# A change to a kernel

A Trainium2 kernel in raw Bass. Each change is traced through the code before it is run; then its result is given, and at the end why.

## The inputs

The reference program's inputs, by name, type and shape:

~~~text
r_dense_features: float32 [512, 128]
ids: int32 [512, 26]
tbl_0: float32 [1000, 128]
tbl_1: float32 [12500, 128]
tbl_2: float32 [1000, 128]
tbl_3: float32 [12500, 128]
tbl_4: float32 [1000, 128]
tbl_5: float32 [1250, 128]
tbl_6: float32 [12500, 128]
tbl_7: float32 [12500, 128]
tbl_8: float32 [125000, 128]
tbl_9: float32 [12500, 128]
tbl_10: float32 [12500, 128]
tbl_11: float32 [12500, 128]
tbl_12: float32 [1250, 128]
tbl_13: float32 [1000, 128]
tbl_14: float32 [1250, 128]
tbl_15: float32 [12500, 128]
tbl_16: float32 [1000, 128]
tbl_17: float32 [1000, 128]
tbl_18: float32 [12500, 128]
tbl_19: float32 [1250, 128]
tbl_20: float32 [1000, 128]
tbl_21: float32 [1000, 128]
tbl_22: float32 [1000, 128]
tbl_23: float32 [1000, 128]
tbl_24: float32 [1000, 128]
tbl_25: float32 [1000, 128]
W_top1: float32 [607, 512]
b_top1: float32 [512]
W_top2: float32 [512, 256]
b_top2: float32 [256]
W_top3: float32 [256, 1]
~~~

## The kernel

This version passes the check below. Lines that stand in the diff are not repeated here, as marked.

~~~python
from contextlib import ExitStack
import concourse.bass as bass
from concourse import mybir
B = 512
D = 128
VOCAB = [1000, 12500, 1000, 12500, 1000, 1250, 12500, 12500, 125000, 12500, 12500, 12500, 1250, 1000,
         1250, 12500, 1000, 1000, 12500, 1250, 1000, 1000, 1000, 1000, 1000, 1000]
NT = len(VOCAB)
F = NT + 1
P = 128
T = B // P
QS = 32
SLOTS = P // 4
# ... lines 14 to 43 stand in the diff
    ITEMS += [("hot", _i)] + AFTER_HOT[_i]
ITEMS += [("group", _t, _g) for _t in range(1, T) for _g in range(NG)]
BANKS, _turned = [], 0
# ... lines 47 to 61 stand in the diff
    return ITEMS.index(("hot", i)) + 1
def zs_done(t, c):
    if t < T - 1:
        return len(WHOLE) * (t + 1)
    return len(WHOLE) * t + PIECES_READ[c]
def pair_rows():
    rows = []
    for f in range(F):
        for k in range(1, SHIFTS + 1):
# ... lines 71 to 77 stand in the diff
    with ExitStack() as ctx:
        def sb(name, shape, dt=fp32):
            return ctx.enter_context(nc.sbuf_tensor(name, shape, dt))
        def pb(name, shape):
            return ctx.enter_context(nc.psum_tensor(name, shape, fp32))
        def sem(name):
# ... lines 84 to 100 stand in the diff
        idle = sb("idle", [P, 512], bf16)
        zs = sb("zs", [P, ZROWS * QS])
        flat = sb("flat", [P, PAIRS])
        pairs = sb("pairs", [KP, PC, P])
# ... lines 105 to 134 stand in the diff
        s_lo = sem("s_lo")
        s_onehot = sem("s_onehot")
        s_tr = sem("s_tr")
        s_act = sem("s_act")
        s_dve = sem("s_dve")
        s_gram = sem("s_gram")
        s_zs = sem("s_zs")
        s_flat = sem("s_flat")
        s_pt = sem("s_pt")
        s_pairs = sem("s_pairs")
        s_pairs_dve = sem("s_pairs_dve")
        s_l1 = sem("s_l1")
# ... lines 147 to 195 stand in the diff
            kind, *which = ITEMS[n]
# ... lines 197 to 236 stand in the diff
                    copy_here(item)
# ... lines 238 to 245 stand in the diff
                    z = bass.AP(z.tensor, z.offset + shift + c * PF * (QS + 1), [z.ap[0], [QS + 1, (end - c) * PF], [shift, SHIFTS]])
                    act.wait_ge(s_zs, zs_done(t, end - 1))
                    if t:
                        act.wait_ge(s_pt, t)
# ... lines 250 to 262 stand in the diff
                else:
# ... lines 264 to 303 stand in the diff
                if i:
# ... lines 305 to 322 stand in the diff
                    without_first(i, 1)
                    compare(i, range(HR))
                for h, half in enumerate(HALVES):
                    dve.wait_ge(s_mid, 2 * i + h + 1)
# ... lines 327 to 372 stand in the diff
            def bank_free(n):
                if BANKS[n] in BANKS[:n]:
                    last = max(m for m in range(n) if BANKS[m] == BANKS[n])
# ... lines 376 to 388 stand in the diff
                        if k % (HR // 2) == 0:
# ... lines 390 to 396 stand in the diff
                pe.wait_ge(s_dense, 16)
                for t in range(T):
                    last = nc.tensor.transpose(p_tr[0][:, t * P : (t + 1) * P], dense_rows[:, t, :], eye)
                last.then_inc(s_tr, 1)
# ... lines 401 to 420 stand in the diff
            pe.wait_ge(s_small, 16)
            for i in range(HOT):
                pick_hot(i)
                for kind, *which in AFTER_HOT[i]:
                    if kind == "dense":
# ... lines 426 to 515 stand in the diff
    from concourse.bass_utils import run_bass_kernel_spmd as run
    nc = bacc.Bacc("TRN2", target_bir_lowering=False, num_devices=1)
    arrays = {}
    def given(name, a):
        a = np.ascontiguousarray(a)
        arrays[name] = a
        return nc.dram_tensor(name, a.shape, mybir.dt.from_np(a.dtype), kind="ExternalInput").ap()
    w1 = np.asarray(inputs["W_top1"])
# ... lines 524 to 531 stand in the diff
        given("hot_ids", np.asarray(inputs["ids"])[:, HOT_TABLES].T),
# ... lines 533 to 540 stand in the diff
~~~

## The check

Each version is built for the chip and then run in the instruction-level simulator with its race detector on. The run must end, and the outputs must be finite and agree with the reference within bounds. A version can fail by a data race, a semaphore race, a deadlock, NaN or inf, wrong values, a read of memory that it has not written, or a refusal by the build. The simulator fills memory that was never written with NaN and refuses most reads of bytes that still belong to an earlier tile. The race detector takes semaphore waits and drains, with what follows from them, as order. Queue order serves between TensorE's matmuls and transposes, except in the row-tile case below; on another engine it does not order a compute instruction's write after an earlier compute instruction's read, whatever the distance. It also counts as data races, when nothing orders them, two engines on one PSUM bank and 32-partition quadrant, reads included; two matmuls from different row tiles of one tiling mode into one bank and quadrant; and two Pool instructions in which different Q7 cores both read or both write the same 16 partitions, the cores being counted from each operand's start partition. A wait on an engine's compute instruction covers its earlier compute instructions. Most reads of SBUF or PSUM bytes last written under another tensor's name are refused, padding included.

## Change 1, to the kernel above

~~~diff
--- before.py
+++ after.py
@@ -14,30 +14,33 @@
 H1, H2 = 512, 256
 N1, N2 = H1 // P, H2 // P
 WARM = 12
-HOT_FROM = [0, 0, 0, 0, 0, 0, 0, 3]
-HOT = len(HOT_FROM)
+HOT = 9
 HOT_ROWS = min(VOCAB)
 HR = 8
 HP = HOT_ROWS // HR
 HALVES = [slice(0, HR // 2), slice(HR // 2, HR)]
+HA = HP // 16 * 16
+RAWS = 3
+LANDED = 32
 HOT_TABLES = [i for i in range(NT) if VOCAB[i] == HOT_ROWS][:HOT]
 TABLES = HOT_TABLES + [i for i in range(NT) if i not in HOT_TABLES]
 FEATURES = [0] + [1 + i for i in TABLES]
-NG = 6
-FIRST_GATHERED = [sum(t >= start for start in HOT_FROM) for t in range(T)]
-STARTS = [[first, first + 4, first + 8, first + 12, first + 16, NT - 1, NT] for first in FIRST_GATHERED]
-GROUPS = [[range(starts[g], starts[g + 1]) for g in range(NG)] for starts in STARTS]
+GATHERED = NT - HOT
+GROUPS = [range(a, min(a + 4, NT)) for a in range(HOT, NT, 4)]
+NG = len(GROUPS)
 SHIFTS = (F - 1) // 2
 ZROWS = F + SHIFTS
 PAIRS = F * SHIFTS
 PC = 3
 KP = PAIRS // PC
 PF = F // PC
+GRAM_PARTS = 8
+PART = SLOTS // GRAM_PARTS
 WHOLE = [(0, F, 0), (F, ZROWS, 0)]
 SECOND_END = 2 * PF + SHIFTS
 PIECES = [(0, PF, 0), (PF + 1, F, PF + 1), (F, SECOND_END, 0), (SECOND_END, ZROWS, SECOND_END - F)]
 PIECES_READ = [1, 3, 4]
-TURNS = [1, 2, 3, 3, 4, 5]
+TURNS = [1, 2, 4, 5, 6, 7]
 AFTER_HOT = [[("dense",)] * (_i == 0) + [("group", 0, _g) for _g in range(NG) if TURNS[_g] == _i] for _i in range(HOT)]
 ITEMS = []
 for _i in range(HOT):
@@ -47,15 +50,12 @@
 for _item in ITEMS:
     BANKS.append(2 + _item[1] % 2 if _item[0] == "hot" else _turned % 2)
     _turned += _item[0] != "hot"
-FILL = [[(0,), (1,), (2, 3), (4,), (), (), (5,)]] + [[(), (0,), (1, 2), (3,), (), (), (4, 5)]] * (T - 3)
-FILL += [[(), (0,), (1, 2), (), (3,), (4, 5), ()], [()] * 7]
-BY_VECTOR = [(), (2, 3, 5)] + [(1, 2, 5)] * (T - 2)
-EYE, HOT_ROW, W3, B1, B2 = 0, P, P + HR, P + HR + N2, P + HR + N2 + N1
-PACKED = B2 + N2
+BY_VECTOR = [(), (1, 3), (1, 3), (1, 3)]
+FILL = [[(0, 1), (2, 3), (4,), ()], [(), (0, 1, 2), (3, 4), ()], [(), (0, 1), (2,), (3, 4)]]
+EYE, HOT_ROW, B1 = 0, P, P + HR
+PACKED = B1 + N1
 def by_vector(item):
     return item[0] == "group" and item[2] in BY_VECTOR[item[1]]
-def hot_columns(i):
-    return slice(HOT_FROM[i] * P, B)
 def copies(n, vector):
     return sum(by_vector(x) == vector for x in ITEMS[: n + 1])
 def hot_done(i):
@@ -71,7 +71,7 @@
             lo, hi = sorted((FEATURES[f], FEATURES[(f + k) % F]))
             rows.append(D + lo * F - lo * (lo + 1) // 2 + hi - lo - 1)
     return rows
-def build(nc, dense, ids, hot_ids, tables, w1, w2, packed, out):
+def build(nc, dense, ids, hot_ids, tables, w1, w2, b2, w3, packed, out, ids_half):
     fp32, bf16, fp16, i32 = mybir.dt.float32, mybir.dt.bfloat16, mybir.dt.float16, mybir.dt.int32
     ALU = mybir.AluOpType
     ACT = mybir.ActivationFunctionType
@@ -84,17 +84,18 @@
             return ctx.enter_context(nc.semaphore(name))
         idx = sb("idx", [P, T, NT], i32)
         dense_rows = sb("dense_rows", [P, T, D])
-        rows = sb("rows", [P, T, NT - FIRST_GATHERED[0], D])
+        rows = sb("rows", [P, T, GATHERED, D])
         xt = sb("xt", [D, T, P, F])
+        xd = sb("xd", [D, T, P])
         small = sb("small", [P, PACKED])
         eye = small[:, EYE : EYE + P]
         hot_row = small[0:HP, HOT_ROW : HOT_ROW + HR]
-        w3s = small[:, W3 : W3 + N2]
         b1s = small[:, B1 : B1 + N1]
-        b2s = small[:, B2 : B2 + N2]
-        ids32 = [sb(f"ids32{i}", [HP, B], i32) for i in range(2)]
-        idb = [sb(f"idb{i}", [HP, B], fp16) for i in range(2)]
-        raw = [sb(f"raw{i}", [HP, HR, D]) for i in range(2)]
+        ids32 = sb("ids32", [P, B], i32)
+        ids_rows = sb("ids_rows", [HOT, B], i32)
+        ids16 = sb("ids16", [HOT, B], fp16)
+        idb = sb("idb", [P, HOT, B], fp16)
+        raw = [sb(f"raw{i}", [HP, HR, D]) for i in range(RAWS)]
         rest = sb("rest", [HP, HR, D])
         parts = [sb(f"parts{i}", [HP, 3, HR, D], bf16) for i in range(2)]
         onehot = [sb(f"onehot{i}", [HP, HR, B], bf16) for i in range(2)]
@@ -105,30 +106,39 @@
         w1s = sb("w1s", [P, 2 + PC, H1])
         w1d = sb("w1d", [P, H1])
         w2s = sb("w2s", [P, N1, H2])
+        ones = sb("ones", [1, P])
+        b2s = sb("b2s", [1, H2])
+        w3s = sb("w3s", [P, H2])
         h1 = sb("h1", [P, N1, P])
-        h2 = sb("h2", [P, N2, P])
-        y = sb("y", [1, B])
+        weighted = sb("weighted", [P, H2])
+        y = sb("y", [P, T])
         p_tr = [pb(f"p_tr{i}", [P, 512]) for i in range(2)]
         p_gram = pb("p_gram", [P, SLOTS * QS])
         p_pair = pb("p_pair", [P, 512])
         p_h1 = [pb(f"p_h1{i}", [P, 512]) for i in range(2)]
         p_h2 = pb("p_h2", [P, 512])
-        p_h2s = [p_h2[:, 0:P], p_pair[:, 3 * P : 4 * P]]
         p_items = p_tr + p_h1
         p_last_pairs = [p_pair, p_tr[0], p_tr[1]]
         s_ids = sem("s_ids")
-        s_hot_ids = [sem(f"s_hot_ids{i}") for i in range(2)]
+        s_first_ids = sem("s_first_ids")
+        s_ids_rows = sem("s_ids_rows")
+        s_ids16 = sem("s_ids16")
+        s_ids_half = sem("s_ids_half")
+        s_idb = [sem(f"s_idb{i}") for i in range(3)]
+        s_first_idb = sem("s_first_idb")
         s_dense = sem("s_dense")
         s_small = sem("s_small")
-        s_w1 = sem("s_w1")
+        s_w1d_in = sem("s_w1d_in")
+        s_w1p = sem("s_w1p")
         s_w2 = sem("s_w2")
-        s_raw = [sem(f"s_raw{i}") for i in range(2)]
+        s_w3 = sem("s_w3")
+        s_first_raw = [sem(f"s_first_raw{h}") for h in range(2)]
+        s_raw = [sem(f"s_raw{i}") for i in range(RAWS)]
         s_rows = [[sem(f"s_rows{t}_{g}") for g in range(NG)] for t in range(T)]
         s_idle = sem("s_idle")
+        s_ones = sem("s_ones")
         s_clear = sem("s_clear")
         s_w1d = sem("s_w1d")
-        s_idb0 = sem("s_idb0")
-        s_idb = sem("s_idb")
         s_hi = sem("s_hi")
         s_rest = sem("s_rest")
         s_mid = sem("s_mid")
@@ -147,49 +157,59 @@
         s_h1a = sem("s_h1a")
         s_h1b = sem("s_h1b")
         s_l2 = sem("s_l2")
-        s_h2a = sem("s_h2a")
-        s_h2b = sem("s_h2b")
-        s_l3 = sem("s_l3")
         s_y = sem("s_y")
         s_out = sem("s_out")
         block = ctx.enter_context(nc.Block())
+        def raw_landed(i):
+            return s_raw[i % RAWS], LANDED * (i // RAWS + (i % RAWS != 0))
         @block.sync
         def _(sp):
             def load_hot(i):
                 table = tables[HOT_TABLES[i]].rearrange("(p k) d -> p k d", k=HR)
-                sp.dma_start(raw[i % 2][:, :, :], table).then_inc(s_raw[i % 2], 16)
-            def load_ids(i):
-                sp.dma_start(ids32[i % 2][:, :], hot_ids[i : i + 1, :].to_broadcast([HP, B])).then_inc(s_hot_ids[i % 2], 16)
+                for part in (slice(0, HA), slice(HA, HP)):
+                    sp.dma_start(raw[i % RAWS][part, :, :], table[part, :, :]).then_inc(s_raw[i % RAWS], 16)
+            def spread_ids(a, b):
+                rows_of = bass.AP(ids_half.tensor, ids_half.offset + a * B, [[0, P], [B, b - a], [1, B]])
+                return sp.dma_start(idb[:, a:b, :], rows_of)
             sp.dma_start(idx[:, :, :], ids.rearrange("(t p) f -> p t f", p=P)).then_inc(s_ids, 16)
-            load_ids(0)
-            load_hot(0)
-            load_ids(1)
+            first = tables[HOT_TABLES[0]].rearrange("(p k) d -> p k d", k=HR)
+            for h, half in enumerate(HALVES):
+                for part in (slice(0, HA), slice(HA, HP)):
+                    sp.dma_start(raw[0][part, half, :], first[part, half, :]).then_inc(s_first_raw[h], 16)
+            sp.wait_ge(s_ids16, 1)
+            sp.dma_start(ids_half, ids16[:, :]).then_inc(s_ids_half, 16)
             load_hot(1)
+            sp.wait_ge(s_ids_half, 16)
+            spread_ids(1, 2).then_inc(s_idb[0], 16)
             sp.dma_start(dense_rows[:, :, :], dense.rearrange("(t p) d -> p t d", p=P)).then_inc(s_dense, 16)
-            for i in range(2, HOT):
-                if i == 2:
-                    sp.wait_ge(s_idb0, 1)
-                else:
-                    sp.wait_ge(s_idb, i - 2)
-                load_ids(i)
-                sp.wait_ge(s_hi, 2 * (i - 1))
-                sp.wait_ge(s_rest, 2 * (i - 1))
+            spread_ids(2, 4).then_inc(s_idb[1], 16)
+            load_hot(2)
+            spread_ids(4, HOT).then_inc(s_idb[2], 16)
+            w1_pairs = w1[2 * D :, :].rearrange("(c p) n -> p c n", p=KP)
+            w2_rows = w2.rearrange("(k p) n -> p k n", p=P)
+            for i in range(RAWS, HOT):
+                sp.wait_ge(s_hi, 2 * (i - RAWS + 1))
+                sp.wait_ge(s_rest, 2 * (i - RAWS + 1))
                 load_hot(i)
-                if i == 2:
-                    sp.dma_start(w1s[:, 0:2, :], w1[0 : 2 * D, :].rearrange("(k p) n -> p k n", p=D)).then_inc(s_w1, 16)
-                    sp.dma_start(w1s[0:KP, 2 : 2 + PC, :], w1[2 * D :, :].rearrange("(c p) n -> p c n", p=KP)).then_inc(s_w1, 16)
-                    sp.dma_start(w2s[:, :, :], w2.rearrange("(k p) n -> p k n", p=P)).then_inc(s_w2, 16)
-            sp.wait_ge(s_y, T)
-            sp.dma_start(out.rearrange("b o -> o b"), y[:, :]).then_inc(s_out, 16)
-            sp.wait_ge(s_out, 16)
+                if i == RAWS:
+                    sp.dma_start(w1s[:, 0:2, :], w1[0 : 2 * D, :].rearrange("(k p) n -> p k n", p=D)).then_inc(s_w1d_in, 16)
+                elif i <= RAWS + PC:
+                    c = i - RAWS - 1
+                    sp.dma_start(w1s[0:KP, 2 + c, :], w1_pairs[:, c, :]).then_inc(s_w1p, 16)
+                elif i == RAWS + PC + 1:
+                    sp.dma_start(w2s[:, :, :], w2_rows).then_inc(s_w2, 16)
+            for t in range(T):
+                sp.wait_ge(s_y, t + 1)
+                sp.dma_start(out[t * P : (t + 1) * P, :], y[:, t : t + 1]).then_inc(s_out, 16)
+            sp.wait_ge(s_out, 16 * T)
         @block.gpsimd
         def _(pool):
             pool.wait_ge(s_ids, 16)
             for t in range(T):
                 for g in range(NG):
-                    for j in GROUPS[t][g]:
+                    for j in GROUPS[g]:
                         pool.indirect_dma_start(
-                            rows[:, t, j - FIRST_GATHERED[0], :], None, tables[TABLES[j]],
+                            rows[:, t, j - HOT, :], None, tables[TABLES[j]],
                             bass.IndirectOffsetOnAxis(ap=idx[:, t, j : j + 1], axis=0),
                         ).then_inc(s_rows[t][g], 16)
         def copy_out(copy, n):
@@ -197,40 +217,43 @@
             bank = p_items[BANKS[n]]
             if kind == "group":
                 t, g = which
-                size, f = len(GROUPS[t][g]), 1 + GROUPS[t][g][0]
+                size, f = len(GROUPS[g]), 1 + GROUPS[g][0]
                 dst = xt[:, t, :, f : f + size].rearrange("d b f -> d f b")
                 return copy(dst, bank[:, 0 : size * P].rearrange("d (f b) -> d f b", f=size))
-            f, t0 = (1 + which[0], HOT_FROM[which[0]]) if which else (0, 0)
-            return copy(xt[:, t0:, :, f], bank[:, t0 * P :].rearrange("d (t b) -> d t b", b=P))
+            f = 1 + which[0] if which else 0
+            return copy(xt[:, :, :, f], bank[:, :].rearrange("d (t b) -> d t b", b=P))
         @block.scalar
         def _(act):
+            act.dma_start(ids_rows[:, :], hot_ids).then_inc(s_ids_rows, 16)
+            act.dma_start(ids32[:, :], hot_ids[0:1, :].to_broadcast([P, B])).then_inc(s_first_ids, 16)
             act.dma_start(small[:, :], packed).then_inc(s_small, 16)
             def copy_here(item):
                 n = ITEMS.index(item)
                 if not by_vector(item):
                     act.wait_ge(s_tr, n + 1)
+                    if item == ("dense",):
+                        nc.scalar.copy(xd[:, :, :], p_items[BANKS[n]][:, :].rearrange("d (t b) -> d t b", b=P))
                     copy_out(nc.scalar.copy, n).then_inc(s_act, 1)
-            def ids_out(i):
-                act.wait_ge(s_hot_ids[i % 2], 16 * (i // 2 + 1))
-                if i >= 2:
-                    act.wait_ge(s_onehot, HR * (i - 1))
-                nc.scalar.copy(idb[i % 2][:, hot_columns(i)], ids32[i % 2][:, hot_columns(i)]).then_inc(s_idb, 1)
             def first_part(i):
-                act.wait_ge(s_raw[i % 2], 16 * (i // 2 + 1))
+                if i:
+                    act.wait_ge(*raw_landed(i))
                 if i >= 2:
                     act.wait_ge(s_tr, hot_done(i - 2))
-                for half in HALVES:
-                    nc.scalar.copy(parts[i % 2][:, 0, half, :], raw[i % 2][:, half, :]).then_inc(s_hi, 1)
+                for h, half in enumerate(HALVES):
+                    if i == 0:
+                        act.wait_ge(s_first_raw[h], LANDED)
+                    nc.scalar.copy(parts[i % 2][:, 0, half, :], raw[i % RAWS][:, half, :]).then_inc(s_hi, 1)
             def second_part(i):
                 for h, half in enumerate(HALVES):
                     act.wait_ge(s_rest, 2 * i + h + 1)
                     nc.scalar.copy(parts[i % 2][:, 1, half, :], rest[:, half, :]).then_inc(s_mid, 1)
             first_part(0)
+            act.dma_start(w3s[:, :], w3.to_broadcast([P, H2])).then_inc(s_w3, 16)
+            act.dma_start(b2s[:, :], b2).then_inc(s_w3, 16)
             second_part(0)
             for i in range(HOT):
                 if i + 1 < HOT:
                     first_part(i + 1)
-                    ids_out(i + 1)
                     second_part(i + 1)
                 copy_here(("hot", i))
                 for item in AFTER_HOT[i]:
@@ -238,8 +261,9 @@
             act.wait_ge(s_small, 16)
             for t in range(T):
                 def fill(step):
-                    for g in FILL[t][step]:
-                        copy_here(("group", t + 1, g))
+                    if t < T - 1:
+                        for g in FILL[t][step]:
+                            copy_here(("group", t + 1, g))
                 def pick(c, end):
                     z = zs[:, :]
                     shift = 1 if t == T - 1 and c == 0 else QS
@@ -250,13 +274,13 @@
                     once = flat[:, c * KP : end * KP].rearrange("p (f k) -> p f k", k=SHIFTS)
                     nc.scalar.copy(once, z).then_inc(s_flat, 1)
                 fill(0)
-                fill(1)
                 if t < T - 1:
                     pick(0, PC)
-                    fill(2)
+                fill(1)
+                if t:
+                    act.wait_ge(s_l1, N1 * t)
+                if t < T - 1:
                     act.wait_ge(s_pt, t + 1)
-                    if t:
-                        act.wait_ge(s_l1, 2 * t)
                     for a, b in ((0, 1), (1, PC)):
                         turned = p_pair[0:KP, a * P : b * P].rearrange("p (c b) -> p c b", b=P)
                         nc.scalar.copy(pairs[:, a:b, :], turned).then_inc(s_pairs, 1)
@@ -264,40 +288,37 @@
                     def pairs_out(c):
                         act.wait_ge(s_pt, t + c + 1)
                         nc.scalar.copy(pairs[:, c, :], p_last_pairs[c][0:KP, 0:P]).then_inc(s_pairs, 1)
-                    act.wait_ge(s_l1, 2 * t)
                     pick(0, 1)
                     pairs_out(0)
                     pick(1, 2)
                     pick(2, 3)
                     pairs_out(2)
-                fill(3)
-                act.wait_ge(s_l1, 2 * t + 1)
-                if t:
-                    act.wait_ge(s_l2, 2 * t)
+                fill(2)
                 for n in range(N1 // 2):
+                    act.wait_ge(s_l1, N1 * t + n + 1)
+                    if t:
+                        act.wait_ge(s_l2, t)
                     nc.scalar.activation(h1[:, n, :], p_h1[0][:, n * P : (n + 1) * P], ACT.Relu,
                                          bias=b1s[:, n : n + 1]).then_inc(s_h1a, 1)
-                fill(4)
-                fill(5)
-                act.wait_ge(s_l2, 2 * t + 1)
-                if t:
-                    act.wait_ge(s_l3, t)
-                nc.scalar.activation(h2[:, 0, :], p_h2s[0], ACT.Relu, bias=b2s[:, 0:1]).then_inc(s_h2a, 1)
-                fill(6)
+                fill(3)
         @block.vector
         def _(dve):
             nc.vector.memset(idle[:, :], 0.0).then_inc(s_idle, 1)
+            nc.vector.memset(ones[:, :], 1.0).then_inc(s_ones, 1)
+            dve.wait_ge(s_ids_rows, 16)
+            nc.vector.tensor_copy(ids16[:, :], ids_rows[:, :]).then_inc(s_ids16, 1)
+            dve.wait_ge(s_first_ids, 16)
+            nc.vector.tensor_copy(idb[0:HP, 0, :], ids32[0:HP, :]).then_inc(s_first_idb, 1)
             dve.wait_ge(s_small, 16)
             def compare(i, ks):
-                if i:
-                    dve.wait_ge(s_idb, i)
-                else:
-                    dve.wait_ge(s_idb0, 1)
+                if i == 0:
+                    dve.wait_ge(s_first_idb, 1)
+                else:
+                    dve.wait_ge(s_idb[(i > 1) + (i > 3)], 16)
                 if i >= 2:
                     dve.wait_ge(s_tr, hot_done(i - 2))
-                cols = hot_columns(i)
                 for k in ks:
-                    nc.vector.tensor_scalar(onehot[i % 2][:, k, cols], idb[i % 2][:, cols], hot_row[:, k : k + 1], None,
+                    nc.vector.tensor_scalar(onehot[i % 2][:, k, :], idb[0:HP, i, :], hot_row[:, k : k + 1], None,
                                             ALU.is_equal).then_inc(s_onehot, 1)
             def without_first(i, h):
                 dve.wait_ge(s_hi, 2 * i + h + 1)
@@ -305,18 +326,17 @@
                     dve.wait_ge(s_mid, 2 * i)
                     dve.wait_ge(s_lo, 2 * i)
                 half = HALVES[h]
-                nc.vector.tensor_sub(rest[:, half, :], raw[i % 2][:, half, :], parts[i % 2][:, 0, half, :]).then_inc(s_rest, 1)
-            dve.wait_ge(s_hot_ids[0], 16)
-            nc.vector.tensor_copy(idb[0][:, :], ids32[0][:, :]).then_inc(s_idb0, 1)
+                nc.vector.tensor_sub(rest[:, half, :], raw[i % RAWS][:, half, :], parts[i % 2][:, 0, half, :]).then_inc(s_rest, 1)
             for i in range(HOT):
                 if i == HOT // 2:
                     nc.vector.memset(p_gram[:, :], 0.0).then_inc(s_clear, 1)
-                    dve.wait_ge(s_w1, 32)
+                if i == HOT - 2:
+                    dve.wait_ge(s_w1d_in, 16)
                     nc.vector.tensor_add(w1d[:, :], w1s[:, 0, :], w1s[:, 1, :]).then_inc(s_w1d, 1)
                 if i == 0:
-                    compare(i, range(HR - 2))
+                    compare(i, range(HR // 2))
                     without_first(i, 0)
-                    compare(i, range(HR - 2, HR))
+                    compare(i, range(HR // 2, HR))
                     without_first(i, 1)
                 else:
                     without_first(i, 0)
@@ -327,46 +347,45 @@
                     dve.wait_ge(s_rest, 2 * i + h + 1)
                     nc.vector.tensor_sub(parts[i % 2][:, 2, half, :], rest[:, half, :], parts[i % 2][:, 1, half, :]).then_inc(s_lo, 1)
             def results_out(t):
-                row = y[:, t * P : (t + 1) * P].rearrange("o (s q) -> o q s", q=4)
-                dve.wait_ge(s_l3, t + 1)
-                nc.vector.tensor_copy(row, p_h2[0:1, N2 * P : (N2 + 1) * P].rearrange("o (q s) -> o q s", q=4)).then_inc(s_y, 1)
+                dve.wait_ge(s_l2, t + 1)
+                nc.vector.scalar_tensor_tensor(weighted[:, :], p_h2[:, 0:H2], 0.0, w3s[:, :], ALU.max, ALU.mult,
+                                               accum_out=y[:, t : t + 1]).then_inc(s_y, 1)
             for t in range(T):
                 def fill(step):
-                    for g in FILL[t][step]:
-                        item = ("group", t + 1, g)
-                        n = ITEMS.index(item)
-                        if by_vector(item):
-                            dve.wait_ge(s_tr, n + 1)
-                            copy_out(nc.vector.tensor_copy, n).then_inc(s_dve, 1)
+                    if t < T - 1:
+                        for g in FILL[t][step]:
+                            item = ("group", t + 1, g)
+                            n = ITEMS.index(item)
+                            if by_vector(item):
+                                dve.wait_ge(s_tr, n + 1)
+                                copy_out(nc.vector.tensor_copy, n).then_inc(s_dve, 1)
                 z = zs[:, :].rearrange("p (g f) -> p g f", f=QS)
                 gram = p_gram[:, :].rearrange("p (s g) -> p g s", g=QS)
+                fill(0)
+                if t == T - 1:
+                    results_out(t - 1)
                 dve.wait_ge(s_gram, t + 1)
                 if t:
                     dve.wait_ge(s_flat, t)
                 for a, b, g in WHOLE if t < T - 1 else PIECES:
                     nc.vector.transpose(z[:, a:b, :], gram[:, g : g + b - a, :]).then_inc(s_zs, 1)
-                if t == T - 1:
+                if t == 0:
+                    dve.wait_ge(s_w3, 32)
+                elif t < T - 1:
+                    results_out(t - 1)
+                else:
                     dve.wait_ge(s_pt, t + 2)
-                    dve.wait_ge(s_l1, 2 * t)
+                    dve.wait_ge(s_l1, N1 * t)
                     nc.vector.tensor_copy(pairs[:, 1, :], p_last_pairs[1][0:KP, 0:P]).then_inc(s_pairs_dve, 1)
-                    results_out(t - 1)
-                for step in (0, 1, 2, 3):
-                    fill(step)
-                dve.wait_ge(s_l1, 2 * t + 2)
-                if t:
-                    dve.wait_ge(s_l2, 2 * t)
+                fill(1)
+                fill(2)
                 for n in range(N1 // 2, N1):
+                    dve.wait_ge(s_l1, N1 * t + n + 1)
+                    if t:
+                        dve.wait_ge(s_l2, t)
                     nc.vector.tensor_scalar(h1[:, n, :], p_h1[1][:, (n - 2) * P : (n - 1) * P], b1s[:, n : n + 1], 0.0,
                                             ALU.add, ALU.max).then_inc(s_h1b, 1)
-                fill(4)
-                fill(5)
-                dve.wait_ge(s_l2, 2 * t + 2)
-                if t:
-                    dve.wait_ge(s_l3, t)
-                nc.vector.tensor_scalar(h2[:, 1, :], p_h2s[1], b2s[:, 1:2], 0.0, ALU.add, ALU.max).then_inc(s_h2b, 1)
-                fill(6)
-                if t < T - 2:
-                    results_out(t)
+                fill(3)
             results_out(T - 1)
         @block.tensor
         def _(pe):
@@ -376,13 +395,12 @@
                     vector = by_vector(ITEMS[last])
                     pe.wait_ge(s_dve if vector else s_act, copies(last, vector))
             def features_copied(t):
-                n = max(ITEMS.index(("group", t, NG - 1)), *(ITEMS.index(("hot", i)) for i in range(HOT) if HOT_FROM[i] <= t))
+                n = max(ITEMS.index(("group", t, NG - 1)), ITEMS.index(("hot", HOT - 1)))
                 pe.wait_ge(s_act, copies(n, False))
                 if copies(n, True):
                     pe.wait_ge(s_dve, copies(n, True))
             def pick_hot(i):
                 n = ITEMS.index(("hot", i))
-                cols = hot_columns(i)
                 bank_free(n)
                 for j, made in enumerate((s_hi, s_mid, s_lo)):
                     for k in range(HR):
@@ -390,7 +408,7 @@
                             pe.wait_ge(made, 2 * i + 1 + k // (HR // 2))
                         if j == 0:
                             pe.wait_ge(s_onehot, HR * i + k + 1)
-                        last = nc.tensor.matmul(p_items[BANKS[n]][:, cols], parts[i % 2][:, j, k, :], onehot[i % 2][:, k, cols],
+                        last = nc.tensor.matmul(p_items[BANKS[n]][:, :], parts[i % 2][:, j, k, :], onehot[i % 2][:, k, :],
                                                 start=j == k == 0, stop=j == 2 and k == HR - 1)
                 last.then_inc(s_tr, 1)
             def turn_dense():
@@ -401,20 +419,56 @@
             def turn_group(t, g):
                 n = ITEMS.index(("group", t, g))
                 bank_free(n)
-                pe.wait_ge(s_rows[t][g], 16 * len(GROUPS[t][g]))
-                for m, j in enumerate(GROUPS[t][g]):
-                    last = nc.tensor.transpose(p_items[BANKS[n]][:, m * P : (m + 1) * P], rows[:, t, j - FIRST_GATHERED[0], :], eye)
+                pe.wait_ge(s_rows[t][g], 16 * len(GROUPS[g]))
+                for m, j in enumerate(GROUPS[g]):
+                    last = nc.tensor.transpose(p_items[BANKS[n]][:, m * P : (m + 1) * P], rows[:, t, j - HOT, :], eye)
                 last.then_inc(s_tr, 1)
-            def layer1(t, k, outputs=range(N1)):
-                for n in outputs:
-                    if k == 0:
-                        w, x = w1d[:, n * P : (n + 1) * P], xt[:, t, :, 0].rearrange("d (s q) -> d q s", q=4)
+            def gram(t, part):
+                if part == 0:
+                    features_copied(t)
+                    if t:
+                        pe.wait_ge(s_zs, zs_done(t - 1, PC - 1))
                     else:
-                        w, x = w1s[0:KP, 1 + k, n * P : (n + 1) * P], pairs[:, k - 1, :]
-                    last = nc.tensor.matmul(p_h1[n // 2][:, n % 2 * P : (n % 2 + 1) * P], w, x, start=k == 0 and n % 2 == 0, stop=k == PC,
-                                            skip_group_check=True)
-                    if k == PC and n % 2:
-                        last.then_inc(s_l1, 1)
+                        pe.wait_ge(s_clear, 1)
+                for s in range(part * PART, (part + 1) * PART):
+                    for q in range(4):
+                        x = xt[:, t, q * SLOTS + s, :]
+                        last = nc.tensor.matmul(p_gram[q * QS : q * QS + F, s * QS : s * QS + F], x, x, start=True, stop=True)
+                if part == GRAM_PARTS - 1:
+                    last.then_inc(s_gram, 1)
+            def layer1_dense(t):
+                if t:
+                    pe.wait_ge(s_h1a, 2 * t)
+                    pe.wait_ge(s_h1b, 2 * t)
+                else:
+                    pe.wait_ge(s_w1d, 1)
+                for n in range(N1):
+                    nc.tensor.matmul(p_h1[n // 2][:, n % 2 * P : (n % 2 + 1) * P], w1d[:, n * P : (n + 1) * P], xd[:, t, :],
+                                     start=n % 2 == 0, stop=False, skip_group_check=True)
+            def turn_pairs(t, c, bank):
+                pe.wait_ge(s_flat, t + (c + 1 if t == T - 1 else 1))
+                return nc.tensor.transpose(bank, flat[:, c * KP : (c + 1) * KP], eye)
+            def layer1(n, c):
+                last = nc.tensor.matmul(p_h1[n // 2][:, n % 2 * P : (n % 2 + 1) * P], w1s[0:KP, 2 + c, n * P : (n + 1) * P],
+                                        pairs[:, c, :], start=False, stop=c == PC - 1, skip_group_check=True)
+                if c == PC - 1:
+                    last.then_inc(s_l1, 1)
+            def layer2_bias(t):
+                if t == 0:
+                    pe.wait_ge(s_w2, 16)
+                    pe.wait_ge(s_w3, 32)
+                    pe.wait_ge(s_ones, 1)
+                else:
+                    pe.wait_ge(s_y, t)
+                nc.tensor.matmul(p_h2[:, 0:H2], ones[:, :], b2s[:, :], start=True, stop=False)
+            def layer2(t, k):
+                if k < N1 // 2:
+                    pe.wait_ge(s_h1a, 2 * t + k + 1)
+                else:
+                    pe.wait_ge(s_h1b, 2 * t + k - 1)
+                last = nc.tensor.matmul(p_h2[:, 0:H2], h1[:, k, :], w2s[:, k, :], start=False, stop=k == N1 - 1)
+                if k == N1 - 1:
+                    last.then_inc(s_l2, 1)
             pe.wait_ge(s_idle, 1)
             for _ in range(WARM):
                 nc.tensor.matmul(p_h1[0][:, :], idle[:, 0:P], idle[:, :], start=True, stop=True)
@@ -426,90 +480,85 @@
                         turn_dense()
                     else:
                         turn_group(*which)
-            def turn_pairs(c, bank):
-                return nc.tensor.transpose(bank[0:KP, :], flat[:, c * KP : (c + 1) * KP], eye)
-            def layer3(t):
-                for k, made in enumerate((s_h2a, s_h2b)):
-                    pe.wait_ge(made, t + 1)
-                    last = nc.tensor.matmul(p_h2[0:1, N2 * P : (N2 + 1) * P], w3s[:, k : k + 1], h2[:, k, :],
-                                            start=k == 0, stop=k == N2 - 1)
-                last.then_inc(s_l3, 1)
             for t in range(T):
                 def fill(step):
-                    for g in FILL[t][step]:
-                        turn_group(t + 1, g)
-                fill(0)
-                features_copied(t)
-                if t:
-                    pe.wait_ge(s_zs, zs_done(t - 1, PC - 1))
-                else:
-                    pe.wait_ge(s_clear, 1)
-                for s in range(SLOTS):
-                    for q in range(4):
-                        x = xt[:, t, 4 * s + q, :]
-                        last = nc.tensor.matmul(p_gram[q * QS : q * QS + F, s * QS : s * QS + F], x, x, start=True, stop=True)
-                last.then_inc(s_gram, 1)
-                if t:
-                    pe.wait_ge(s_h1a, 2 * t)
-                    pe.wait_ge(s_h1b, 2 * t)
-                else:
-                    pe.wait_ge(s_w1d, 1)
-                    pe.wait_ge(s_act, copies(ITEMS.index(("hot", HOT - 1)), False))
-                fill(1)
-                layer1(t, 0)
-                fill(2)
-                if t:
+                    if t < T - 1:
+                        for g in FILL[t][step]:
+                            turn_group(t + 1, g)
+                if t == 0:
+                    for part in range(GRAM_PARTS):
+                        gram(0, part)
+                        if part == GRAM_PARTS // 4:
+                            fill(0)
+                    layer1_dense(0)
+                    fill(1)
+                else:
+                    if t == T - 1:
+                        layer2(t - 1, 2)
+                        layer2(t - 1, 3)
+                        for part in range(GRAM_PARTS // 2):
+                            gram(t, part)
+                        layer1_dense(t)
+                        for part in range(GRAM_PARTS // 2, GRAM_PARTS):
+                            gram(t, part)
+                        layer2_bias(t)
+                    else:
+                        layer2(t - 1, 2)
+                        layer2(t - 1, 3)
+                        layer1_dense(t)
+                        fill(1)
+                if t < T - 1:
+                    if t:
+                        pe.wait_ge(s_pairs, 2 * t)
+                    for c in range(PC):
+                        last = turn_pairs(t, c, p_pair[0:KP, c * P : (c + 1) * P])
+                    last.then_inc(s_pt, 1)
+                    fill(2)
+                    ahead = t + 1 < T - 1
+                    if t == 0:
+                        pe.wait_ge(s_w1p, 16 * PC)
+                    pe.wait_ge(s_pairs, 2 * t + 1)
+                    for n in range(N1):
+                        layer1(n, 0)
+                        if ahead and n == 1:
+                            gram(t + 1, 0)
+                    pe.wait_ge(s_pairs, 2 * t + 2)
+                    for n in range(N1):
+                        if ahead:
+                            gram(t + 1, n + 1)
+                        for c in range(1, PC):
+                            layer1(n, c)
+                    fill(3)
+                    if ahead:
+                        gram(t + 1, 5)
+                    layer2_bias(t)
+                    layer2(t, 0)
+                    if ahead:
+                        gram(t + 1, 6)
+                    layer2(t, 1)
+                    if ahead:
+                        gram(t + 1, 7)
+                else:
                     pe.wait_ge(s_pairs, 2 * t)
-                pe.wait_ge(s_flat, t + 1)
-                if t < T - 1:
-                    for c in range(PC):
-                        last = turn_pairs(c, p_pair[:, c * P : (c + 1) * P])
-                    last.then_inc(s_pt, 1)
-                    fill(3)
+                    turn_pairs(t, 0, p_last_pairs[0][0:KP, 0:P]).then_inc(s_pt, 1)
                     pe.wait_ge(s_pairs, 2 * t + 1)
-                    layer1(t, 1)
+                    layer1(0, 0)
+                    turn_pairs(t, 1, p_last_pairs[1][0:KP, 0:P]).then_inc(s_pt, 1)
+                    layer1(1, 0)
+                    turn_pairs(t, 2, p_last_pairs[2][0:KP, 0:P]).then_inc(s_pt, 1)
+                    layer1(2, 0)
+                    layer1(3, 0)
+                    pe.wait_ge(s_pairs_dve, 1)
+                    for n in range(N1):
+                        layer1(n, 1)
                     pe.wait_ge(s_pairs, 2 * t + 2)
-                else:
-                    turn_pairs(0, p_last_pairs[0][:, 0:P]).then_inc(s_pt, 1)
-                    layer3(t - 1)
-                    pe.wait_ge(s_pairs, 2 * t + 1)
-                    layer1(t, 1, [0])
-                    pe.wait_ge(s_flat, t + 2)
-                    turn_pairs(1, p_last_pairs[1][:, 0:P]).then_inc(s_pt, 1)
-                    layer1(t, 1, [1])
-                    pe.wait_ge(s_flat, t + 3)
-                    turn_pairs(2, p_last_pairs[2][:, 0:P]).then_inc(s_pt, 1)
-                    layer1(t, 1, range(2, N1))
-                for n in range(N1):
-                    for c in range(1, PC):
-                        if t == T - 1 and n == 0:
-                            if c == 1:
-                                pe.wait_ge(s_pairs_dve, 1)
-                            else:
-                                pe.wait_ge(s_pairs, 2 * t + c)
-                        layer1(t, 1 + c, [n])
-                fill(4)
-                if t == 0:
-                    pe.wait_ge(s_w2, 16)
-                else:
-                    pe.wait_ge(s_y, t)
-                def layer2(k, n):
-                    return nc.tensor.matmul(p_h2s[n], w2s[:, k, n * P : (n + 1) * P], h1[:, k, :], start=k == 0, stop=k == N1 - 1)
-                for k in range(N1 // 2):
-                    pe.wait_ge(s_h1a, 2 * t + k + 1)
-                    for n in range(N2):
-                        layer2(k, n)
-                fill(5)
-                for n in range(N2):
-                    for k in range(N1 // 2, N1):
-                        if n == 0:
-                            pe.wait_ge(s_h1b, 2 * t + k - 1)
-                        last = layer2(k, n)
-                    last.then_inc(s_l2, 1)
-                fill(6)
-                if t < T - 2:
-                    layer3(t)
-            layer3(T - 1)
+                    layer1(0, 2)
+                    layer1(1, 2)
+                    layer1(2, 2)
+                    layer2(t, 0)
+                    layer1(3, 2)
+                    for k in range(1, N1):
+                        layer2(t, k)
 def kernel(**inputs):
     import numpy as np
     import concourse.bacc as bacc
@@ -524,8 +573,7 @@
     order = list(range(D)) + list(range(w1.shape[0] - D, w1.shape[0])) + pair_rows()
     rows = np.zeros((P, HR), np.float32)
     rows[:HP] = np.arange(HOT_ROWS).reshape(HP, HR)
-    by_tile = [np.asarray(inputs[x]).reshape(-1, P).T for x in ("W_top3", "b_top1", "b_top2")]
-    packed = np.concatenate([np.eye(P, dtype=np.float32), rows] + by_tile, axis=1)
+    packed = np.concatenate([np.eye(P, dtype=np.float32), rows, np.asarray(inputs["b_top1"]).reshape(N1, P).T], axis=1)
     args = [
         given("dense", inputs["r_dense_features"]),
         given("ids_", np.asarray(inputs["ids"])[:, TABLES]),
@@ -533,8 +581,11 @@
         [given(f"table{i}", inputs[f"tbl_{i}"]) for i in range(NT)],
         given("w1", w1[order]),
         given("w2", inputs["W_top2"]),
+        given("b2", np.asarray(inputs["b_top2"]).reshape(1, H2)),
+        given("w3", np.asarray(inputs["W_top3"]).reshape(1, H2)),
         given("packed", packed),
         nc.dram_tensor("out", (B, 1), mybir.dt.float32, kind="ExternalOutput").ap(),
+        nc.dram_tensor("ids_half", (HOT, B), mybir.dt.float16).ap(),
     ]
     build(nc, *args)
     return run(nc, [arrays], core_ids=[0]).results[0]["out"]
~~~

### Trace

1. Diff inventory.
 - Constants: HOT 8→9, RAWS=3, `HA`=112, LANDED=32, NG=5, new TURNS/FILL/BY_VECTOR, `HOT_FROM` gone.
 - Buffers: `xd`, `ids_rows`, `ids16`, `idb` [P,9,512], three `raw`, `ones`, `b2s`, `w3s`, `weighted`, `y` [P,T]; `h2` gone.
 - Semaphores: `s_first_raw`, `s_raw`×3, `s_idb`×3, `s_w1d_in`, `s_w1p`, `s_w3`; `s_l3`, `s_h2a`, `s_h2b` gone.
 - SP/Act queues: ids through DRAM `ids_half`, split hot loads, weights spread over the loop, per-tile output.
 - ScalarE/VectorE: per-`n` waits on `s_l1`, a single `s_l2` per tile, `scalar_tensor_tensor` into `y`.
 - TensorE: gram in 8 parts, gram of t+1 interleaved with layer1 of t, layer2 with batch on partitions, bias by a K=1 matmul.
 - Host: `b2`, `w3`, `ids_half` arguments, smaller `packed`.

2. Tables and space. VOCAB holds twelve 1000s, so nine hot tables exist. GATHERED=17 and GROUPS are 9–12, 13–16, 17–20, 21–24, 25. The printed buffers add to about 186,000 bytes per partition (`xt` 55,296, `rows` 34,816, `onehot` 16,384 the largest) against roughly 212,992 usable. PSUM is 2+2+1+2+1 = 8 banks. Both fit.

3. Do the raw loads share a count wrongly? `raw_landed(1)` = (s_raw[1], 32), `raw_landed(3)` = (s_raw[0], 32), `raw_landed(8)` = (s_raw[2], 96). Each load is two DMAs of 16. The next pair on a semaphore is issued after `sp.wait_ge(s_hi, 2 * (i - RAWS + 1))`, and `s_hi` follows the wait for the previous pair; `s_rest` guards the other reader of `raw`. For i=3 that is 2 and 2, the counts of hot table 0. It closes. `s_first_raw[h]` gets two DMAs and is awaited at 32, the full count.

4. Do the ids arrive before use? `ids_rows` is awaited before the cast to `ids16`; SP waits `s_ids16`, writes `ids_half`, waits `s_ids_half` 16, and only then spreads. `compare` picks semaphore 0 for i=1, 1 for i=2,3, and 2 for i≥4, which matches slices 1:2, 2:4, 4:9. Slice 0 comes from `ids32` under `s_first_idb`. Values up to 999 in fp16 are exact.

5. Batch order. Gram of `xt[:, t, q * SLOTS + s, :]` lands on partitions q*32+f; the 32×32 transpose puts s on partitions, so `zs` partition q*32+s is the natural batch index. `xd` is unpermuted too, and `y[:, t]` goes out in plain rows. Consistent.

6. Does layer1_dense(0) overwrite hot results in `p_h1`? The explicit `s_act` wait for the last hot item was removed. `gram(0, 0)` runs earlier and `features_copied(0)` waits for copies through hot 8, so both banks are free.

7. Is there a deadlock in the first trips? t=0: PE's `gram(1, 0)` needs Act's copy of group (1,4), made in `fill(2)` after the `pairs` copies, which need only `s_pt` 1. DVE's (1,1) and (1,3) are copied before its h1 loop. t=1: PE `layer2(0,2)` and `layer2(0,3)` precede everything, so `results_out(0)` meets `s_l2` 1 and `layer2_bias(1)` meets `s_y` 1. No cycle.
 t=3: `turn_pairs(3,0)` needs `s_flat` 4, whose pick needs `s_zs` 7; then `s_pairs` 7, `s_flat` 5 and 6, `s_pairs_dve` 1, `s_pairs` 8. These come in a feasible order.

8. p_h2. Bias uses start=True, then four accumulating matmuls on the same columns. DVE reads after `s_l2` t+1 and PE rewrites after `s_y` t. Ordered. The K=1 bias operands `ones` and `b2s` are both on partition 0 and awaited through `s_ones` and `s_w3` 32.

9. p_h1 and the finer `s_l1`. Formerly the increment came only when `k == PC and n % 2`, when both halves of a bank were finished. Now `layer1` has
 `if c == PC - 1: last.then_inc(s_l1, 1)`
 for every n, with n=0 and n=1 both in `p_h1[0]` and n=2 and n=3 in `p_h1[1]`. Act does
 `act.wait_ge(s_l1, N1 * t + n + 1)` then reads `p_h1[0][:, n * P : (n + 1) * P]`.
 Can the read for n=0 overlap PE's write for n=1?

10. Run at t=0. PE waits `s_pairs` 2, then for n=0 issues gram(1,1), layer1(0,1), layer1(0,2), and `s_l1` becomes 1. For n=1 it issues gram(1,2), layer1(1,1), layer1(1,2), writing `p_h1[0][:, 128:256]`. Act's wait for n=0 is `s_l1` ≥ 1; the `s_l2` wait is skipped at t=0. So Act reads columns 0:128 of bank `p_h1[0]`, partitions 0–127, once layer1(0,2) is done.
 Does PE wait on Act in between? `gram(1, 2)` has no wait (only part 0 does), and `layer1` has none. The first later wait on `s_h1a` is in `layer2(0, 0)`, after all four outputs. Nothing orders the read with layer1(1,1).

11. Disjoint columns do not help: the Trainium skill's PSUM page states that TensorE writing and ScalarE or VectorE reading one bank × quadrant collide even at disjoint columns. The check counts that as a data race. The gram part between them is mere elapsed time, 16 small matmuls, and gives no order.

12. The same pattern recurs on VectorE: `s_l1` 3 lets it read n=2 from `p_h1[1]` while layer1(3,1) and layer1(3,2) write that bank. At t=1 the `s_l2` ≥ 1 wait was met earlier and does not help. At t=3, `layer1(0, 2)` releases Act to read `p_h1[0]` beside `layer1(1, 2)`; the first later wait on Act is in `layer2(t, 0)`, and it comes after layer1(2,2).

13. Remaining places. p_gram: gram(t+1) writes wait on `zs_done(t, 2)`. The last pairs in `p_tr` follow `features_copied(3)`. `scalar_tensor_tensor` has one PSUM and one SBUF input, as the skill allows. The DMA of a `y` column follows `s_y`. Nothing fails before step 10.

14. Weighing: building looks legal, no wait is stuck, and values would agree. The one fault is the per-n release of a half-finished `p_h1` bank, unordered on every schedule and in every tile. The forecast is a data race by PSUM bank conflict, first met at t=0 between ScalarE's read for n=0 and TensorE's layer1 write for n=1.

Verdict before the run: it fails with a data race (chance of passing: 5 in 100).

### Result

The version failed with a data race.

~~~text
PsumBankConflict: PSUM bank conflict (core 0): PE WRITE(p_h10) and the earlier Activation READ(p_h10) both use PSUM bank 5, partitions 0-31, and nothing orders them: the earlier instruction is Activation instruction #64 and engine PE is only synchronized with Activation instructions through #63.
Prior Instruction I-435 : ACT Activation wait:S[s_l1]>=1 out=[dt.float32@h1_set:[[512, 128], [1, 128]]] in=[dt.float32@p_h10_set:[[512, 128], [1, 128]], dt.float32@small_set+136:[[140, 128], [1, 1]], 1, 0] func=ActivationFunctionType.Relu  update:S[s_h1a]++1
Current Instruction I-1406 :  PE Matmult out=[dt.float32@p_h10_set+128:[[512, 128], [1, 128]]] in=[dt.float32@pairs_set+128:[[384, 117], [1, 128]], dt.float32@w1s_set+1664:[[2560, 117], [1, 128]]] start_tensor_calc=False stop_tensor_calc=False tile_size=(128, 128) tile_position=(0, 0) 
~~~

## Trying a fix

Steps 9 to 12 found this fault: I-435 is ScalarE's n=0 read after `s_l1` 1, and I-1406 (`pairs` +128, `w1s` +1664, `p_h10` +128) is layer1(1,1). Each reader must wait for its whole bank; VectorE's n=2 wait needs the same.

~~~diff
--- before.py
+++ after.py
@@ -296,5 +296,5 @@
                 fill(2)
                 for n in range(N1 // 2):
-                    act.wait_ge(s_l1, N1 * t + n + 1)
+                    act.wait_ge(s_l1, N1 * t + N1 // 2)
                     if t:
                         act.wait_ge(s_l2, t)
@@ -381,5 +381,5 @@
                 fill(2)
                 for n in range(N1 // 2, N1):
-                    dve.wait_ge(s_l1, N1 * t + n + 1)
+                    dve.wait_ge(s_l1, N1 * t + N1)
                     if t:
                         dve.wait_ge(s_l2, t)
~~~

Counts 4t+2 and 4t+4 follow the last writes to `p_h1[0]` and `p_h1[1]`. No deadlock arises: PE issues layer1(1,2) before `layer2(t, 0)` and layer1(3,2) before `layer2(t, 2)`, also at t=3. The next writes already wait on `s_h1a` and `s_h1b`. What remains is a fault behind the first, such as the K=1 bias matmul sharing `p_h2` with full-height matmuls; a pass is likelier. Chance of passing: 83 in 100.

The patched version passed the check.

The run confirms that both whole-bank waits pass the check; the patched version was not run on a chip. The patch cures the fault: each read now follows the last `layer1` write to its bank. It gives up the per-n overlap inside a bank, so `s_l1` still counts each n but no reader uses the odd counts. The doubted bias matmul in `p_h2` raised no error. The two edits were not tested apart.

## Why change 1 failed

The deciding rule, in the check and on the Trainium skill's PSUM page, goes by bank and 32-partition quadrant, so disjoint columns need an order too. Before the change, the guard `k == PC and n % 2` made one increment stand for a finished bank.

On a chip the skill page has overlapping accesses raise `PSUM_COLLISION` and return wrong read data. Whether these two overlap in time was not run.

The trace in hindsight. Steps 9 to 11 decided it, and they hold. Bank 5 in the message is `p_h1[0]`, after two banks of `p_tr`, two of `p_gram` and one of `p_pair`. Recounted: `s_raw` targets 32, 32 and 96, the 16 matmuls of a gram part, and at t=3 `s_zs` 7, `s_flat` 4 to 6, `s_pairs` 7 and 8.

Step 12's VectorE case on `p_h1[1]` is the same fault; the patched version lacks it, through the wait for `N1 * t + N1`. The patched version keeps the buffers of step 2 and the orders of steps 3 to 8, so the doubts about deadlock, ids, batch order and space are settled as far as the simulator goes.

To carry over. When a change makes a completion semaphore finer, check that each TensorE write to the PSUM bank and 32-partition quadrant that a reader on another engine reads is still ordered with that read, for example before the count the reader waits for or behind a wait that covers the read, since disjoint columns do not separate two engines.
